# A change to a kernel

A Trainium2 kernel in raw Bass. Each change is traced through the code before it is run; then its result is given, and at the end why.

## The inputs

From the reference program:

~~~python
kernel_name = 'mk_conv_preact_d2_conv_nchw384_r2_38612b'
~~~

The reference program's inputs, by name, type and shape:

~~~text
x: float32 [4, 192, 32, 32]
L0_conv_ln_w: float32 [48]
L0_conv_ln_b: float32 [48]
L0_conv_w_qkv: float32 [80, 48]
L0_conv_bn1_g: float32 [80]
L0_conv_bn1_b: float32 [80]
L0_conv_bn1_m: float32 [80]
L0_conv_bn1_v: float32 [80]
L0_conv_w_proj: float32 [192, 192]
L0_conv_bn2_g: float32 [192]
L0_conv_bn2_b: float32 [192]
L0_conv_bn2_m: float32 [192]
L0_conv_bn2_v: float32 [192]
L1_conv_temperature: float32 [8, 1, 1]
L1_conv_qkv_w: float32 [576, 192]
L1_conv_proj_w: float32 [192, 192]
L1_conv_proj_b: float32 [192]
L1_conv_dw1_w: float32 [192, 192, 1, 1]
L1_conv_dw1_b: float32 [192]
L1_conv_dw2_w: float32 [192, 1, 3, 3]
L1_conv_dw2_b: float32 [192]
L1_conv_cp_in_w: float32 [32, 192, 1, 1]
L1_conv_cp_in_b: float32 [32]
L1_conv_ci1_w: float32 [32, 32, 1, 1]
L1_conv_ci1_b: float32 [32]
L1_conv_ci2a_w: float32 [32, 1, 3, 3]
L1_conv_ci2a_b: float32 [32]
L1_conv_ci2b_w: float32 [32, 1, 7, 7]
L1_conv_ci2b_b: float32 [32]
L1_conv_ci2c_w: float32 [32, 32, 1, 1]
L1_conv_ci2c_b: float32 [32]
L1_conv_cp_out_w: float32 [192, 32, 1, 1]
L1_conv_cp_out_b: float32 [192]
L1_conv_sp_in_w: float32 [96, 192, 1, 1]
L1_conv_sp_in_b: float32 [96]
L1_conv_sp_dw_w: float32 [96, 1, 3, 3]
L1_conv_sp_dw_b: float32 [96]
L1_conv_sp_out_w: float32 [192, 48, 1, 1]
L1_conv_sp_out_b: float32 [192]
~~~

## The kernel

This version passes the check below. Parts that the changes do not touch are left out, as marked.

~~~python
from contextlib import ExitStack
import numpy as np
import concourse.bass as bass
from concourse import mybir
F32 = mybir.dt.float32
F32R = mybir.dt.float32r
ALU = mybir.AluOpType
ACT = mybir.ActivationFunctionType
AX_X = mybir.AxisListType.X
B, C, HH, WW = 4, 192, 32, 32
N = HH * WW
P = 128
CH = C // 2
GROUP = C // 32
PD, QK = 48, 16
QKV = 2 * QK + PD
NKT = N // P
HB = N // 2
QB = N // 4
# ... lines 20 to 25 left out
SP2 = 64
SPN = SP2 + PD
CB = C - P
# ... lines 29 to 67 left out
    def of(self, b):
        return self.sems[self.slot[b]]
class Tiles:
    pass
def build(nc, x, params, out):
    with ExitStack() as ctx:
        def sb(name, shape, dt=F32, on=ctx):
            return on.enter_context(nc.sbuf_tensor(name, shape, dt))
        def psum(name, shape):
            return ctx.enter_context(nc.psum_tensor(name, shape, F32))
        def sem(name):
            return ctx.enter_context(nc.semaphore(name))
# ... lines 80 to 84 left out
        def chainf(name, *counts):
            return chain(name, SLOTF, TURNF, counts)
# ... lines 87 to 89 left out
        psB = psum("psB", [P, N])
# ... lines 91 to 94 left out
        def par(name):
            parts, off, cols = AT[name]
            return wt[0:parts, off:off + cols]
# ... lines 98 to 102 left out
        ident, ones = par("ident"), par("ones")
# ... lines 104 to 135 left out
        wq = sb("wq", [P, 2, 2 * C])
# ... lines 137 to 149 left out
        xs = [sb(f"x_{b}", [P, 3, HB]) for b in range(B)]
# ... lines 151 to 161 left out
        stats = [[stat_tiles(i, b) for b in range(B)] for i in range(2)]
        def block1_tiles(i, on):
# ... lines 164 to 171 left out
            t.ks = sb(f"ks_{i}", [P, N], F32R, on=on)
            t.vt = sb(f"vt_{i}", [P, NKT, SP2], on=on)
# ... lines 174 to 176 left out
            t.pT = [sb(f"pT{j}_{i}", [P, N], on=on) for j in range(2)]
# ... lines 178 to 180 left out
        def front_tiles():
            t = Tiles()
# ... lines 183 to 192 stand in the diff
            t.rq = sb("rq", [CH, 2])
            t.smx = sb("smx", [CH, 2])
            t.ssum = sb("ssum", [CH, 2])
            t.srec = sb("srec", [CH, 2])
            t.nrm = sb("nrm", [CH, 4])
            t.rn = sb("rn", [CH, 4])
            t.F = [psB[:, 0:HB], psB[:, HB:N]]
# ... lines 200 to 228 left out
        one, back = [], []
        with ExitStack() as early:
            one.append(block1_tiles(0, early))
        front = front_tiles()
# ... lines 233 to 238 left out
        front.cpA = sb("cpA", [P, PW, PW])
        front.cpB = sb("cpB", [P, BH, PW])
# ... lines 241 to 244 left out
        one[0].scoreT_ps, one[1].scoreT_ps = psR, psA
        one[0].cen_ps, one[1].cen_ps = psR[:, 0:HB], psA[:, 0:HB]
        one[0].row_ps, one[1].row_ps = psR[:, HB:N], psO
        one[0].max_ps, one[1].max_ps = psR, psA
        one[0].den_ps, one[1].den_ps = psR[:, 0:HB], psA[:, 0:HB]
        one[0].y_ps, one[1].y_ps = psR, psA
        one[0].yB_ps, one[1].yB_ps = psS, psO
        one[0].gm_ps, one[1].gm_ps = (psS, psS), (psO, psO)
        one[0].o_ps, one[1].o_ps = psS, psO
        back[0].R = [psR[:, 0:HB], psR[:, HB:N], psS[:]]
        back[1].R = [psA[:, 0:HB], psA[:, HB:N], psO[:]]
        TAIL = (2, 0, 1)
        s_w1, s_w2, s_w3 = sem("params1_loaded"), sem("params2_loaded"), sem("block2_params_loaded")
        s_vec = sem("channel_vectors_loaded")
        s_one = sem("slot1_constants")
        s_gm = sem("group_matrices_spread")
        s_zf = sem("front_borders_zeroed")
        s_zb = [sem(f"back_borders_zeroed_{i}") for i in range(2)]
        s_gav = sem("group_matrices_loaded")
        s_mem, s_fill = sem("vector_constants"), sem("pool_constants")
# ... lines 265 to 270 stand in the diff
        gav0, xc_s, var_s, rbp_s, qkp_s, mx_s, tm_s = chain1("block1_products", 1, 1, 1, 1, 3, NKT, 1)
        st_s, = chain1("scores_t", NKT)
# ... lines 273 to 278 left out
        xa_s, sq_s, rb_s, qk_s, qm_s, ex_s, oc_s = chain1("block1_scalar_steps", 2, 1, 1, 2, 2, NKT, 1)
        xm_s, = chain1("relu_normed", 2)
        grr0, rT_s, grr1 = chain1("block1_rstd", 1, 1, 1)
        gst, gav_s, gmm, grr = (gst0, gst1), (gav0, gav1), (gmm0, gmm1), (grr0, grr1)
        (xtp_s, gp_s, tup_s, sc_s, kn_s, kr_s, at_s, mp_s) = chainf("front_products", 3, 2, 2, 1, 1, 1, 1, 3)
# ... lines 284 to 290 stand in the diff
        rn_s, = chainf("inverse_norms", 1)
        tpd_s, = chain2("t_shifted_copies", 32)
        ud_s, = chain2("ci2a_shifted_copies", 48)
        X_s, = chainf("normed2", 2)
        c1_s, = chainf("conv1_products", 2)
        spi_s, spo_s = chain2("spatial_products", 2, 2)
        cv_s, = chainf("conv2_steps", 16)
        dv_s, gu_s = chain2("spatial_vector_steps", 8, 2)
        ce_s, = chainf("conv1_padded", 5)
        cf_s, = chainf("conv2_first_tap", 2)
        spe_s, df_s, gl_s, th_s = chain2("spatial_scalar_steps", 2, 1, 2, 3)
        s_out = [sem(f"out_stored_{b}") for b in range(B)]
        bn1 = par("bn1")
# ... lines 304 to 307 left out
        def rows(n):
            return slice(n * CB, (n + 1) * CB)
        def packed(g):
            return slice(g * SP2, g * SP2 + 2 + 3 * QK)
# ... lines 312 to 318 stand in the diff
            def twice(src):
                return src.unsqueeze(0).broadcast_to([2] + list(src.shape))
# ... lines 321 to 325 left out
            def load_x(b):
                xb = x[b].rearrange("h c n -> (h c) n")
                sp.dma_start(wide(xs[b]), xb[0:P, :]).then_inc(x_in[b][0], 16)
                for n in range(2):
                    sp.dma_start(xs[b][rows(n), 2, :], xb[P:C, n * HB:(n + 1) * HB]).then_inc(x_in[b][1], 16)
# ... lines 331 to 334 left out
            def load_biases():
                bias = dram("row_dw1_b")[CH:CH + 1, :].rearrange("o c -> c o")
                sp.dma_start(bdw1[:, 0:1], bias[0:P, :]).then_inc(s_w3, 16)
                sp.dma_start(bdw1[:, 1:2], twice(bias[P:C, :])).then_inc(s_w3, 16)
                bias = dram("row_cp_in_b")[CH:CH + 1, :].rearrange("o c -> c o")
                sp.dma_start(bcp[:],
                             bias.unsqueeze(0).broadcast_to([4, C6, 1])).then_inc(s_w3, 16)
# ... lines 342 to 355 left out
            def store(c):
                ob = out[c].rearrange("h c n -> (h c) n")
                for n in range(2):
                    sp.wait_ge(*oo_s(c, n + 1))
                    sp.dma_start(ob[0:P, n * HB:(n + 1) * HB], xs[c][:, n, :]).then_inc(s_out[c], 16)
# ... lines 361 to 368 stand in the diff
            for i in range(2, B):
                load_x(i)
# ... lines 371 to 386 left out
        def _(pe):
            mm = nc.tensor.matmul
            def columns(o, w, x, start=True, stop=True):
                half = o.shape[0] // 2
                for j in range(2):
                    p = slice(j * half, (j + 1) * half) if o.shape[0] == P else slice(j * SP2, min((j + 1) * SP2, o.shape[0]))
                    last = mm(o[p], w[:, p], x, start=start, stop=stop, skip_group_check=True)
                return last
            def setup_ln():
                pe.wait_ge(s_w1, 16)
                pe.wait_ge(s_ln, 2)
                mm(psA[0:QKV, 0:PD + 1], par("wqkvT"), lnmat[:], start=True, stop=True).then_inc(s_pe, 1)
# ... lines 399 to 404 left out
            def setup_bias():
                pe.wait_ge(s_ln, 4)
                pe.wait_ge(*gmm[0](0, 1))
# ... lines 408 to 410 left out
            def setup2():
# ... lines 412 to 421 left out
                mm(psA[:, N - 8:N - 7], par("ci2cT_rep"), par("b_ci2b"), start=True, stop=True).then_inc(s_pe, 1)
# ... lines 423 to 433 left out
            def group_means(i, b):
                s, ps = stats[i][b], one[SLOT1[b]].gm_ps[i]
                if i == 0 and b == 0:
                    pe.wait_ge(s_gm, 1)
                if i == 0 and TURN1[b]:
                    pe.wait_ge(*x2_s(b - 1, 2))
                    pe.wait_ge(*gmm[1](b - 1, 1))
                pe.wait_ge(*gst[i](b, 6))
                o = ps[:, 0:24].rearrange("p (v s k) -> p v s k", v=2, s=2)
                for v in range(2):
                    columns(o[:, v, :, 0:4], gav[:, 0, v, :], s.mv[:, :, 0:4])
                    last = columns(o[:, v, :, 4:6], gav[:, 1, v, :], s.mv[:, :, 4:6])
                last.then_inc(gav_s[i].of(b), 1)
# ... lines 447 to 452 stand in the diff
            def pixel_var(b):
                s = one[SLOT1[b]]
                pe.wait_ge(*sq_s(b, 1))
                for t in range(4):
                    last = columns(s.row_ps[:, 2 * t:2 * t + 2], s.sq[:, t * P:(t + 1) * P], par("mean_rows"))
                last.then_inc(var_s.of(b), 1)
            def spread(s, ps):
                for t in range(4):
                    for n in range(2):
                        last = mm(ps[rows(n), t * P:(t + 1) * P],
                                  s.rT[:, 2 * t + n:2 * t + n + 1].broadcast_to([P, SP2]), ident,
# ... lines 464 to 575 left out
            def conv1_a(c):
                if c == 0:
                    pe.wait_ge(s_zf, n_zf)
                    pe.wait_ge(s_su2, 8)
                    pe.wait_ge(*nm_s(1, NKT))
                else:
                    pe.wait_ge(*mce_s(c - 1, 3))
# ... lines 583 to 591 left out
            def conv1_last(c):
# ... lines 593 to 595 left out
                columns(front.F[0], wc1B[:, P:2 * P], pair[c % 2].X[:, 2, :], start=False).then_inc(c1_s.of(c), 1)
# ... lines 597 to 601 left out
            def gram_x(c):
# ... lines 603 to 606 left out
                for k in range(NKT):
                    last = mm(front.F[1][rows(k % 2), 0:C], front.xT[:, k, P:C], front.xT[:, k, :],
                              start=(k < 2), stop=(k >= NKT - 2))
                last.then_inc(gp_s.of(c), 1)
            def gram_w(c):
                pe.wait_ge(*ge_s(c, 2))
                for k in range(2):
                    last = columns(front.F[0][:, 0:2 * C], front.gram[:, k, 0:P], wq[:, k, :], k == 0, k == 1)
                last.then_inc(tup_s.of(c), 1)
                for k in range(2):
                    last = mm(front.F[1][rows(k), 0:2 * C], front.gram[:, k, P:C], wq[:, k, :], start=True, stop=True)
                last.then_inc(tup_s.of(c), 1)
            def head_scores(c):
# ... lines 620 to 627 stand in the diff
                flat = front.xT[:].rearrange("p t c -> p (t c)")
                for k in range(4):
                    for v in range(2):
# ... lines 631 to 647 stand in the diff
                wv = par2("wv")
                for h in range(2):
                    last = columns(front.F[0][:, h * C:(h + 1) * C], front.att[:, h * CH:h * CH + P], wv[:, h, :])
                last.then_inc(mp_s.of(c), 1)
                for h in range(2):
                    columns(front.F[1][:, h * CH:(h + 1) * CH], wv[:, h, 0:P], front.attT[:, h, :])
                for n in range(2):
                    for h in range(2):
                        last = mm(front.F[1][rows(n), C + h * CH:C + (h + 1) * CH], wv[:, h, P:C], front.attT[:, h, :],
                                  start=True, stop=True)
                last.then_inc(mp_s.of(c), 1)
            def t_weights(c):
                pe.wait_ge(*mae_s(c, 1))
# ... lines 661 to 668 left out
            def t_product(c):
                t = back[SLOT2[c]]
                pe.wait_ge(s_zb[SLOT2[c]], n_zb)
# ... lines 672 to 674 left out
                pe.wait_ge(*mce_s(c, 3))
# ... lines 676 to 682 left out
            def ci1_product(c):
                t = back[SLOT2[c]]
                pe.wait_ge(*t4_s(c, 1))
                columns(t.R[0][:, 0:1], par("w_ci1"), t.tsum[:]).then_inc(cip_s.of(c), 1)
# ... lines 687 to 779 left out
            def proj2_a(c):
# ... lines 781 to 783 left out
                for n in range(2):
                    columns(t.R[TAIL[n]], wph[:, 0:P], t.uu[:, n, :], stop=False)
            def proj2_b(c):
                t = back[SLOT2[c]]
                for n in range(2):
                    last = mm(t.R[TAIL[n]], wphB[rows(n), 0:P], t.uu[rows(n), 2, :], start=False, stop=True, skip_group_check=True)
                last.then_inc(op_s.of(c), 1)
            def proj2_last(c):
                t = back[SLOT2[c]]
                pe.wait_ge(*zz_s(c, 3))
                pe.wait_ge(*ae_s(c, 3))
                ps = t.R[TAIL[2]]
# ... lines 796 to 801 stand in the diff
                mm(bank[:, 0:QB], ident, wt[:, 0:QB], start=True, stop=True)
            def fill_scores():
                fill(psB[:, HB:N])
# ... lines 805 to 807 left out
            def fill_first():
                fill(psR[:, HB:N])
            def fill_last():
# ... lines 811 to 816 stand in the diff
            group_means(0, 0)
            keep_warm()
# ... lines 819 to 950 left out
            center(2)
            pixel_var(2)
# ... lines 953 to 963 stand in the diff
            v_product(2)
# ... lines 965 to 1006 left out
            map_mean(0)
# ... lines 1008 to 1014 stand in the diff
            attended_a(0)
# ... lines 1016 to 1018 left out
            attended_last_b(0)
# ... lines 1020 to 1026 stand in the diff
            group_means(1, 2)
            attn_weights(1)
# ... lines 1029 to 1084 left out
            pv(3, 4)
            scores_t(3, 6)
# ... lines 1087 to 1093 stand in the diff
            denominators(3)
            denominator_rows(3)
            proj2_last(1)
# ... lines 1097 to 1103 stand in the diff
            fill_last()
            fill_last()
# ... lines 1106 to 1131 left out
            ci2b(2, 3)
            sp_out_a(2)
# ... lines 1134 to 1143 stand in the diff
            t_product(3)
            fill_end()
# ... lines 1146 to 1184 left out
        def _(dve):
            v = nc.vector
            def setup_zeros():
                v.memset(gav[:], 0.0).then_inc(s_mem, 1)
# ... lines 1189 to 1312 left out
            def channel_stats(i, b, k):
# ... lines 1314 to 1317 left out
                v.bn_stats(stats[i][b].st6[:, 2 * k:2 * k + 2, :], xs[b][:, k, :]).then_inc(gst[i].of(b), 1)
            def moments(i, b):
# ... lines 1320 to 1322 left out
                v.tensor_tensor(s.msq[:], s.st6[:, :, 1], s.st6[:, :, 1], ALU.mult).then_inc(g.of(b), 1)
                dve.wait_ge(*g(b, 5))
                v.scalar_tensor_tensor(s.mv[:, 1, :], s.st6[:, :, 2], 2.0 / HB, s.msq[:],
                                       ALU.mult, ALU.add).then_inc(g.of(b), 1)
            def group_stats(i, b):
                s, g, ps = stats[i][b], gmm[i], one[SLOT1[b]].gm_ps[i]
                dve.wait_ge(*gav_s[i](b, 1))
                v.tensor_reduce(s.gm[:], ps[:, 0:24].rearrange("p (v s k) -> p v s k", v=2, s=2),
                                AX_X, ALU.add).then_inc(g.of(b), 1)
                dve.wait_ge(*g(b, 1))
                v.tensor_tensor(s.gsq[:], s.gm[:, :, 0], s.gm[:, :, 0], ALU.mult).then_inc(g.of(b), 1)
                dve.wait_ge(*g(b, 2))
                v.scalar_tensor_tensor(s.gvar[:], s.gm[:, :, 1], EPS, s.gsq[:],
                                       ALU.add, ALU.subtract).then_inc(g.of(b), 1)
            def group_shift(i, b):
# ... lines 1338 to 1343 stand in the diff
                v.tensor_scalar(s.pv8[:], s.row_ps[:, 0:NKT], EPS, None, ALU.add).then_inc(pv_s.of(b), 1)
            def layer_norm(b):
                s = one[SLOT1[b]]
                if b < 2:
                    dve.wait_ge(s_fill, 2)
                dve.wait_ge(*rb_s(b, 1))
                v.tensor_tensor(s.xn[0:SPN, :], s.cen_ps[0:SPN, :], s.rb[:], ALU.mult).then_inc(xn_s.of(b), 1)
            def q_low(b):
                s = one[SLOT1[b]]
                dve.wait_ge(*qk_s(b, 1))
                v.scalar_tensor_tensor(s.qs[:], q_ps[b], bkq[:, 1:2], s.qs[:].bitcast(F32),
                                       ALU.add, ALU.subtract).then_inc(ql_s.of(b), 1)
            def k_low(b):
                s = one[SLOT1[b]]
                dve.wait_ge(*qk_s(b, 2))
                v.scalar_tensor_tensor(s.ks[:], k_ps[:], bkq[:, 0:1], s.ks[:].bitcast(F32),
                                       ALU.add, ALU.subtract).then_inc(ql_s.of(b), 1)
            def v_copy(b):
                s = one[SLOT1[b]]
                if b == 0:
                    dve.wait_ge(s_mem, 5)
# ... lines 1365 to 1367 left out
                v.tensor_copy(s.vt[:, :, 0:PD + 1].rearrange("p (n t) c -> p t n c", n=2),
                              s.o_ps[:, 0:NKT * (PD + 1)].rearrange("p (t n c) -> p t n c", t=4, n=2)).then_inc(vt_s.of(b), 1)
            def row_max(b, j):
                s = one[SLOT1[b]]
                dve.wait_ge(*mx_s(b, j + 1))
                if b < 2:
                    t = j // 2 + 4 * (j % 2)
                    v.tensor_reduce(s.nm[:, t:t + 1], score_ps[b][j % 2][:], AX_X, ALU.max, negate=True).then_inc(nm_s.of(b), 1)
                else:
                    v.tensor_reduce(s.nmp[:, j % 2, j // 2:NKT:4], psA[:].rearrange("p (g n) -> p g n", g=2), AX_X, ALU.max,
                                    negate=True).then_inc(nm_s.of(b), 1)
# ... lines 1379 to 1392 left out
            def attn_relu(b):
# ... lines 1394 to 1396 left out
                for n in range(2):
                    p = slice(n * SP2, n * SP2 + PD)
                    v.scalar_tensor_tensor(s.xm[0:PD, n, :], s.osb[p, :], 0.0, s.row_ps[p, :],
                                           ALU.max, ALU.mult).then_inc(xo_s.of(b), 1)
            def block1_out(b, k):
                s = one[SLOT1[b]]
                dve.wait_ge(*(y_s, yb_s)[k](b, 1))
                if k == 0:
                    v.scalar_tensor_tensor(wide(xs[b]), s.y_ps[:], bias2[:, 0:1], wide(xs[b]),
                                           ALU.add, ALU.add).then_inc(x2_s.of(b), 1)
                else:
                    v.scalar_tensor_tensor(xs[b][:, 2, :], s.yB_ps[:, 0:HB], bias2[:, 1:2], xs[b][:, 2, :],
                                           ALU.add, ALU.add).then_inc(x2_s.of(b), 1)
            def normed(c):
                s = stats[1][c]
                dve.wait_ge(*gmm[1](c, 4))
                if c >= 2:
                    dve.wait_ge(*ap_s(c - 2, 1))
                v.tensor_scalar(wide(pair[c % 2].X), wide(xs[c]), s.gr[:, 0:1], s.gb[:, 0:1],
                                ALU.mult, ALU.add).then_inc(X_s.of(c), 1)
            def gram_copy(c, k):
                dve.wait_ge(*gp_s(c, k + 1))
# ... lines 1419 to 1425 stand in the diff
            def inverse_norms(c):
                dve.wait_ge(*rn_s(c, 1))
                for h in range(2):
                    v.tensor_scalar(front.dk[:, h, :], ident[0:CH, 0:CH], front.rn[:, 2 + h:3 + h], None,
# ... lines 1430 to 1452 stand in the diff
                v.tensor_copy(front.wma[:], front.F[0][0:CH, 0:2 * C].rearrange("p (h c) -> p h c", h=2)).then_inc(mae_s.of(c), 1)
            def copy_wmc(c):
                dve.wait_ge(*mp_s(c, 3))
                v.tensor_copy(pair[c % 2].wmc[:, 0, :], front.F[0][:, 0:C6]).then_inc(mce_s.of(c), 1)
                for n in range(2):
                    v.tensor_copy(pair[c % 2].wmc[rows(n), 1 + n, :], front.F[0][rows(n), C6:2 * C6]).then_inc(mce_s.of(c), 1)
            def pad_t(c):
# ... lines 1460 to 1462 left out
                for q in (2, 3):
                    p = slice(q * C6, (q + 1) * C6)
                    v.tensor_scalar(img[0:C6, 1 + 8 * q:9 + 8 * q, 1:1 + WW],
                                    t.R[0][p, 0:QB].rearrange("p (y x) -> p y x", x=WW), bcp[p, 0:1], None,
                                    ALU.add).then_inc(tpc_s.of(c), 1)
            def ci1_scale(c):
                t = back[SLOT2[c]]
                dve.wait_ge(*cip_s(c, 1))
                v.tensor_scalar(t.ci1[:, 2:3], t.R[0][:, 0:1], 1.0 / N, par("b_ci1"), ALU.mult, ALU.add).then_inc(ci_s.of(c), 1)
            def ci1_weights(c):
                t = back[SLOT2[c]]
                dve.wait_ge(s_mem, 5)
                dve.wait_ge(*ci_s(c, 1))
                v.tensor_scalar(t.ci1[:, 0:2], parity[:], t.ci1[:, 2:3], None, ALU.mult).then_inc(ci_s.of(c), 1)
                dve.wait_ge(*ci_s(c, 2))
                for k in (2, 0, 1):
                    v.tensor_scalar(t.wco[:, k, :], par("wcoT"), t.ci1[:, k:k + 1], None,
                                    ALU.mult).then_inc(ci_s.of(c), 1)
# ... lines 1481 to 1485 left out
            def gate_one(c):
                t = back[SLOT2[c]]
                dve.wait_ge(*gt_s(c, 2))
                v.tensor_scalar(t.gate2[:], t.gate[:], 1.0, None, ALU.add).then_inc(g2_s.of(c), 1)
# ... lines 1490 to 1499 left out
            def sp_conv(c, k):
# ... lines 1501 to 1508 left out
                v.scalar_tensor_tensor(acc, t.spp[:, dy:dy + HH, dx:dx + WW], par("w_spdw")[:, tap:tap + 1], acc,
                                       ALU.mult, ALU.add).then_inc(dv_s.of(c), 1)
            def gelu_product(c, n):
# ... lines 1512 to 1514 left out
                v.tensor_tensor(t.gmul[n * SP2:n * SP2 + PD, :], t.gl[SP2:SPN, px], t.dd[SP2:SPN, px],
                                ALU.mult).then_inc(gu_s.of(c), 1)
            def gate_attended(c, k):
# ... lines 1518 to 1520 left out
                v.scalar_tensor_tensor(t.uu[:, k, :], t.th[:, k, :], 1.0, t.uu[:, k, :],
                                       ALU.add, ALU.mult).then_inc(uu_s.of(c), 1)
            def merge(c, k):
# ... lines 1524 to 1527 left out
                v.scalar_tensor_tensor(t.uu[:, k, :], pair[c % 2].cx[:, k, :], t.gate2[:, k // 2:k // 2 + 1], t.uu[:, k, :],
                                       ALU.mult, ALU.add).then_inc(zz_s.of(c), 1)
            def result(c, k):
                t = back[SLOT2[c]]
                dve.wait_ge(*(op_s, opb_s)[k // 2](c, 1))
                v.scalar_tensor_tensor(xs[c][:, k, :], t.R[TAIL[k]], b_pr[:, k // 2, :], xs[c][:, k, :],
                                       ALU.add, ALU.add).then_inc(oo_s.of(c), 1)
# ... lines 1535 to 1541 left out
            moments(0, 0)
            channel_stats(0, 1, 0)
# ... lines 1544 to 1549 stand in the diff
            setup_weights()
            pixel_var(0)
# ... lines 1552 to 1868 left out
        def _(act):
            a = nc.scalar.activation
            ID = ACT.Identity
            def load_small():
                act.wait_ge(s_mem, 1)
# ... lines 1874 to 1877 left out
                act.dma_start(rawb[:], params[P - CH:CH, off:off + cols].unsqueeze(0).broadcast_to([2, CB, cols])).then_inc(s_vec, 16)
                act.dma_start(bn2h[:].rearrange("p f h -> p (f h)"), dram("bn2")[0:CH, :]).then_inc(s_vec, 16)
            def setup_ln():
                act.wait_ge(s_w1, 16)
                a(lnmat[:, PD:PD + 1], par("ln_b"), ID).then_inc(s_ln, 1)
            def zero(o, done):
                one_col = ident[0:o.shape[0], 0:1]
                for _ in o.shape[2:]:
                    one_col = one_col.unsqueeze(1)
                a(o, one_col.broadcast_to(list(o.shape)), ID, scale=0.0).then_inc(done, 1)
            def zero_front(k):
                e = PW - 1
                if k == 0:
                    act.wait_ge(s_w1, 16)
# ... lines 1892 to 1898 stand in the diff
                up = t.up[:].rearrange("p (y x) -> p y x", x=UW)
                e, far = PW - 1, UW - 9
# ... lines 1901 to 1905 left out
            def normed1(b):
                s, g = one[SLOT1[b]], stats[0][b]
                if b == 0:
                    act.wait_ge(s_mem, 4)
# ... lines 1910 to 1918 stand in the diff
                a(s.sq[:], s.cen_ps[0:SPN, :], ACT.Square).then_inc(sq_s.of(b), 1)
            def relu_normed(b, k):
                s, g = one[SLOT1[b]], stats[0][b]
                act.wait_ge(*gmm[0](b, 4))
                o, i = ((wide(s.xm), wide(xs[b])), (s.xm[:, 2, :], xs[b][:, 2, :]))[k]
                a(o, i, ACT.Relu, bias=g.gb[:, k:k + 1], scale=g.gr[:, k:k + 1]).then_inc(xm_s.of(b), 1)
            def rstd_copy(b):
                s = one[SLOT1[b]]
                act.wait_ge(*rbp_s(b, 1))
                a(s.rb[:], s.row_ps[0:SPN, :], ACT.Copy).then_inc(rb_s.of(b), 1)
            def q_high(b):
# ... lines 1930 to 1933 left out
                a(s.qs[:], q_ps[b], ID, bias=mkb[:, 1:2], scale=marks[:, 2:3]).then_inc(qk_s.of(b), 1)
            def k_high(b):
                s = one[SLOT1[b]]
                act.wait_ge(*qkp_s(b, 2))
                a(s.ks[:], k_ps[:], ID, bias=mkb[:, 0:1], scale=marks[:, 1:2]).then_inc(qk_s.of(b), 1)
            def max_copy(b):
                s = one[SLOT1[b]]
                act.wait_ge(*tm_s(b, 1))
                for g in range(2):
                    a(s.qs[g * SP2:g * SP2 + 2, :], s.max_ps[0:2, g * HB:(g + 1) * HB], ACT.Copy).then_inc(qm_s.of(b), 1)
            def exps(b, t):
# ... lines 1945 to 1948 left out
                a(s.pT[t % 2][:], s.scoreT_ps[:], ACT.Exp).then_inc(ex_s.of(b), 1)
            def attn_out(b):
                s = one[SLOT1[b]]
                act.wait_ge(*pvd_s(b, NKT))
                a(s.osb[:], s.o_ps[:], ACT.Copy).then_inc(oc_s.of(b), 1)
            def normed2(c):
                s = stats[1][c]
                act.wait_ge(*gmm[1](c, 4))
                if c >= 2:
                    act.wait_ge(*apb_s(c - 2, 1))
                a(pair[c % 2].X[:, 2, :], xs[c][:, 2, :], ID, bias=s.gb[:, 1:2], scale=s.gr[:, 1:2]).then_inc(X_s.of(c), 1)
            def pad_conv1(c, k):
# ... lines 1961 to 1964 left out
                if k < 2:
                    a(front.cpA[:, 1 + 16 * k:17 + 16 * k, 1:1 + WW], img, ID, bias=bdw1[:, 0:1]).then_inc(ce_s.of(c), 1)
                    return
                a(front.cpB[:, 1:17, 1:1 + WW], img, ID, bias=bdw1[:, 1:2]).then_inc(ce_s.of(c), 1)
                a(front.cpB[0:CB, 17:18, 1:1 + WW], img[CB:P, 0:1, :], ID, bias=bdw1[CB:P, 1:2]).then_inc(ce_s.of(c), 1)
                a(front.cpB[CB:P, 0:1, 1:1 + WW], img[0:CB, 15:16, :], ID, bias=bdw1[0:CB, 1:2]).then_inc(ce_s.of(c), 1)
            def conv2_first(c, k):
# ... lines 1972 to 1976 left out
                a(acc, img, ID, bias=b_dw2[:, k, :], scale=dw2w[:, k, 0:1]).then_inc(cf_s.of(c), 1)
            def copy_xT(c, k):
                act.wait_ge(*xtp_s(c, k + 1))
                ps = front.F[(1, 0, 1)[k]]
# ... lines 1981 to 1985 left out
                    i = ps.rearrange("p (t n c) -> p t n c", t=4, n=2)
# ... lines 1987 to 2000 stand in the diff
                a(front.attT, front.F[1][0:CH, 0:2 * CH].rearrange("p (h c) -> p h c", h=2), ACT.Copy).then_inc(ate_s.of(c), 1)
            def copy_wmt(c):
                act.wait_ge(*mp_s(c, 2))
                a(pair[c % 2].wmt[:], front.F[1][:, 0:C], ACT.Copy).then_inc(mte_s.of(c), 1)
                a(pair[c % 2].wmtB[:, 0:P], front.F[1][:, C:C + P], ACT.Copy).then_inc(mte_s.of(c), 1)
                for n in range(2):
                    a(pair[c % 2].wmtB[rows(n), P + n * CB:P + (n + 1) * CB], front.F[1][rows(n), C + P:2 * C],
                      ACT.Copy).then_inc(mte_s.of(c), 1)
            def pad_t(c):
# ... lines 2010 to 2012 left out
                for q in range(2):
                    p = slice(q * C6, (q + 1) * C6)
                    a(img[0:C6, 1 + 8 * q:9 + 8 * q, 1:1 + WW],
                      t.R[0][p, 0:QB].rearrange("p (y x) -> p y x", x=WW), ID, bias=bcp[p, :]).then_inc(tpa_s.of(c), 1)
            def copy_t(c):
# ... lines 2018 to 2020 left out
                a(t.t4[:], t.R[0][:, 0:QB], ID, bias=bcp[:], accum_out=t.tsum[:]).then_inc(t4_s.of(c), 1)
            def pad_ci2a(c):
# ... lines 2023 to 2025 left out
                for q in range(4):
                    p0 = q * C6
                    a(img[0:C6, 9 + 8 * q:17 + 8 * q, 9:9 + WW],
                      t.R[0][p0:p0 + C6, 0:QB].rearrange("p (y x) -> p y x", x=WW), ID,
                      bias=par("b_ci2a")[p0:p0 + C6, :]).then_inc(ue_s.of(c), 1)
            def channel_gate(c):
                t = back[SLOT2[c]]
                act.wait_ge(*cm_s(c, 1))
                for k in range(2):
                    a(t.gate[:, k:k + 1], t.R[0][:, k:k + 1], ACT.Tanh, bias=hbias[:, k, 1:2],
                      scale=0.5 / N).then_inc(gt_s.of(c), 1)
            def pad_sp(c, n):
                t = back[SLOT2[c]]
                act.wait_ge(*spi_s(c, n + 1))
                a(t.spp[:, 1 + 16 * n:17 + 16 * n, 1:1 + WW],
                  t.R[1 + n][0:SPN, :].rearrange("p (y x) -> p y x", x=WW), ID,
                  bias=par("b_spi")).then_inc(spe_s.of(c), 1)
            def sp_first(c):
                t = back[SLOT2[c]]
                act.wait_ge(*spe_s(c, 2))
                a(t.dd[:].rearrange("p (y x) -> p y x", x=WW), t.spp[:, 0:HH, 0:WW], ID, bias=par("b_spdw"),
                  scale=par("w_spdw")[:, 0:1]).then_inc(df_s.of(c), 1)
# ... lines 2048 to 2051 left out
            def spatial_tanh(c, k):
                t = back[SLOT2[c]]
                act.wait_ge(*spo_s(c, k // 2 + 1))
                a(t.th[:, k, :], t.R[(1, 2, 1)[k]], ACT.Tanh, scale=0.5,
                  bias=hbias[:, k // 2, 0:1]).then_inc(th_s.of(c), 1)
            def attended_bias(c, k):
                t = back[SLOT2[c]]
                act.wait_ge(*(ap_s, apb_s)[k // 2](c, 1))
                a(t.uu[:, k, :], t.R[TAIL[k]], ID, bias=b_cp[:, k // 2, :]).then_inc(ae_s.of(c), 1)
# ... lines 2061 to 2101 left out
            zero_back(0, 3)
            exps(1, 4)
# ... lines 2104 to 2109 stand in the diff
            attn_out(1)
            zero_back(0, 4)
# ... lines 2112 to 2121 left out
            copy_xT(0, 1)
            copy_xT(0, 2)
# ... lines 2124 to 2132 stand in the diff
            pad_sp(0, 0)
            pad_sp(0, 1)
# ... lines 2135 to 2147 left out
            relu_normed(2, 0)
            pad_ci2a(0)
# ... lines 2150 to 2155 stand in the diff
            exps(2, 2)
            exps(2, 3)
            exps(2, 4)
            gelu(0, 0)
            gelu(0, 1)
            exps(2, 5)
            exps(2, 6)
            channel_gate(0)
            spatial_tanh(0, 0)
# ... lines 2165 to 2171 stand in the diff
            attended_bias(0, 0)
            attended_bias(0, 1)
# ... lines 2174 to 2193 left out
            q_high(3)
            k_high(3)
# ... lines 2196 to 2201 stand in the diff
            spatial_tanh(1, 0)
            spatial_tanh(1, 1)
# ... lines 2204 to 2213 left out
            exps(3, 4)
            relu_normed(3, 1)
# ... lines 2216 to 2222 stand in the diff
            pad_sp(2, 0)
            pad_sp(2, 1)
# ... lines 2225 to 2243 left out
            zero_back(1, 6)
            pad_ci2a(2)
# ... lines 2246 to 2257 stand in the diff
            copy_attT(3)
            sp_first(3)
# ... lines 2260 to 2278 left out
        def _(pool):
# ... lines 2280 to 2283 left out
            def setup_ln():
                g.memset(mhalf[:], -0.5).then_inc(s_fill, 1)
                pool.wait_ge(s_fill, 3)
                pool.wait_ge(s_su, 1)
                rsqrt(isd1[:], var1[:]).then_inc(s_isd, 1)
            def setup_fill():
                for i in range(2):
                    last = g.memset(one[i].xn[:], 1.0)
                last.then_inc(s_fill, 1)
                for tile in (wp2B, wc1B, wphB):
                    last = g.memset(tile[:, P:2 * P], 0.0)
                last.then_inc(s_fill, 1)
# ... lines 2296 to 2329 left out
def constants():
# ... lines 2331 to 2336 left out
    for n in range(2):
        rows = slice(n * SP2, n * SP2 + PD)
# ... lines 2339 to 2407 left out
~~~

## The check

Each version is built for the chip and then run in the instruction-level simulator with its race detector on. The run must end, and the outputs must be finite and agree with the reference within bounds. A version can fail by a data race, a semaphore race, a deadlock, NaN or inf, wrong values, a read of memory that it has not written, or a refusal by the build. The simulator fills memory that was never written with NaN and refuses most reads of bytes that still belong to an earlier tile. The race detector takes semaphore waits and drains, with what follows from them, as order. Queue order serves between TensorE's matmuls and transposes, except in the row-tile case below; on another engine it does not order a compute instruction's write after an earlier compute instruction's read, whatever the distance. It also counts as data races, when nothing orders them, two engines on one PSUM bank and 32-partition quadrant, reads included; two matmuls from different row tiles of one tiling mode into one bank and quadrant; and two Pool instructions in which different Q7 cores both read or both write the same 16 partitions, the cores being counted from each operand's start partition. A wait on an engine's compute instruction covers its earlier compute instructions. Most reads of SBUF or PSUM bytes last written under another tensor's name are refused, padding included.

## Change 1, to the kernel above

~~~diff
--- before.py
+++ after.py
@@ -183,10 +183,13 @@
             t.xT = sb("xT", [P, NKT, C])
             t.prd = t.xT[:].rearrange("p t c -> p (t c)")[:, 0:4 * C].rearrange("p (v c) -> p v c", v=2)
             t.gram = sb("gram", [P, 2, C])
-            t.tu = sb("tu", [P, 2, 2 * C])
+            t.tu = sb("tu", [P, 2, 2 * C + CB // 2])
             t.dk = sb("dk", [CH, 2, CH])
-            t.rk = sb("rk", [CH, 2, CH])
-            t.se = sb("se", [CH, 2, CH])
+            t.st = sb("st", [CH, 2 * CH + CB // 2])
+            t.sc = sb("sc", [CH, 2, CH])
+            t.ds = sb("ds", [CH, 2, CH])
+            t.sx = sb("se", [CH, 2 * CH + CB // 2])
+            t.se = t.sx[:, 0:2 * CH].rearrange("p (h c) -> p h c", h=2)
             t.att = sb("attT", [CH, 2 * CH + CB // 2])
             t.attT = t.att[:, 0:2 * CH].rearrange("p (h c) -> p h c", h=2)
             t.wma = sb("wma", [CH, 2, C])
@@ -265,6 +268,7 @@
         s_isd = sem("setup_rsqrt")
         s_ln = sem("lnmat_ready")
         s_mark = sem("row_marks")
+        s_xa0 = sem("first_image_half_normed")
         s_pe = sem("setup_products")
         s_su, s_su2 = sem("setup_vector_steps"), sem("setup2_vector_steps")
         x_in = [[sem(f"x_in_{h}_{b}") for h in range(2)] for b in range(B)]
@@ -284,7 +288,7 @@
         (tt_s, cip_s, ca_s, cb_s, cm_s, ap_s, op_s) = chain2("back_products", 1, 1, 1, 1, 1, 1, 1)
         apb_s, = chain2("attended_last_channels", 1)
         opb_s, = chain2("proj2_last_channels", 1)
-        (ge_s, prd_s, nrm_s, dk_s, sm_s, mae_s, mce_s) = chainf("front_vector_steps", 2, 1, 1, 2, 8, 1, 3)
+        (ge_s, prd_s, nrm_s, dk_s, sm_s, mae_s, mce_s) = chainf("front_vector_steps", 2, 1, 1, 2, 7, 1, 3)
         (tpc_s, ci_s, pr_s, g2_s, uu_s, zz_s, oo_s) = chain2("back_vector_steps", 2, 5, 1, 1, 3, 3, 3)
         (xte_s, tue_s, rk_s, se_s, ate_s, mte_s) = chainf("front_scalar_steps", 3, 2, 1, 2, 1, 4)
         (tpa_s, t4_s, ue_s, gt_s, ae_s) = chain2("back_scalar_steps", 2, 1, 4, 2, 3)
@@ -312,7 +316,7 @@
         def thirds(t):
             return t.rearrange("p (g r) -> p g r", g=2)[:, :, 2:2 + 3 * QK].rearrange("p g (j c) -> p g j c", j=3)
         n_vec, n_w3 = 16 * 4, 16 * 12
-        n_zf, n_zb = 9, 9
+        n_zf, n_zb = 12, 9
         block = ctx.enter_context(nc.Block())
         @block.sync
         def _(sp):
@@ -361,8 +365,8 @@
                 sp.wait_ge(*oo_s(c, 3))
                 for n in range(2):
                     sp.dma_start(ob[P:C, n * HB:(n + 1) * HB], xs[c][rows(n), 2, :]).then_inc(s_out[c], 16)
+            load_x(0)
             sp.dma_start(wt[:, 0:N1], params[:, 0:N1]).then_inc(s_w1, 16)
-            load_x(0)
             load_x(1)
             sp.dma_start(wt[:, N1:N2], params[:, N1:N2]).then_inc(s_w2, 16)
             load_blocks()
@@ -447,6 +451,8 @@
             def center(b):
                 s = one[SLOT1[b]]
                 pe.wait_ge(*xa_s(b, 2))
+                if b == 0:
+                    pe.wait_ge(s_xa0, 1)
                 if b == 1:
                     pe.wait_ge(*ql_s(0, 2))
                 columns(s.cen_ps[0:SPN, :], par("center"), s.xa[:]).then_inc(xc_s.of(b), 1)
@@ -620,8 +626,8 @@
                 pe.wait_ge(*tue_s(c, 2))
                 for h in range(2):
                     for k in range(2):
-                        last = columns(front.F[0][:, h * CH:(h + 1) * CH], front.tu[:, k, h * CH:h * CH + P],
-                                       wq[:, k, C + h * CH:C + (h + 1) * CH], k == 0, k == 1)
+                        last = columns(front.F[0][:, h * CH:(h + 1) * CH], front.tu[:, k, C + h * CH:C + h * CH + P],
+                                       wq[:, k, h * CH:(h + 1) * CH], k == 0, k == 1)
                 last.then_inc(sc_s.of(c), 1)
             def norms(c):
                 pe.wait_ge(*prd_s(c, 1))
@@ -631,17 +637,16 @@
                         o = 2 * C * v + k * CH
                         last = columns(front.F[1][:, k:k + 1], flat[:, o:o + P], ones[:, 0:1], v == 0, v == 1)
                 last.then_inc(kn_s.of(c), 1)
-            def k_norm_rows(c):
+            def k_scaled(c):
                 pe.wait_ge(*dk_s(c, 2))
+                pe.wait_ge(*rk_s(c, 1))
                 for h in range(2):
-                    for j in range(2):
-                        last = mm(front.F[1][rows(j), h * CH:(h + 1) * CH], ones[0:CH, 0:SP2], front.dk[:, h, :],
-                                  start=True, stop=True)
+                    last = columns(front.F[1][:, h * CH:(h + 1) * CH], front.st[:, h * CH:h * CH + P], front.dk[:, h, :])
                 last.then_inc(kr_s.of(c), 1)
-            def transpose_attn(c):
-                pe.wait_ge(*sm_s(c, 8))
+            def divided_attn(c):
+                pe.wait_ge(*sm_s(c, 7))
                 for h in range(2):
-                    last = nc.tensor.transpose(front.F[1][0:CH, h * CH:(h + 1) * CH], front.se[:, h, :], ident[0:CH, 0:CH])
+                    last = columns(front.F[1][:, h * CH:(h + 1) * CH], front.sx[:, h * CH:h * CH + P], front.ds[:, h, :])
                 last.then_inc(at_s.of(c), 1)
             def attn_weights(c):
                 pe.wait_ge(*ate_s(c, 1))
@@ -796,6 +801,10 @@
                 for n in range(2):
                     mm(ps[rows(n), :], wph[:, P:C], t.uu[:, n, :], start=True, stop=False, skip_group_check=True)
                 columns(ps, wphB[:, P:2 * P], t.uu[:, 2, :], False).then_inc(opb_s.of(c), 1)
+            def warm_up(k):
+                if k == 0:
+                    pe.wait_ge(s_fill, 1)
+                mm(psB[:, HB:N][:, 0:QB], one[0].xn[:, 0:P], one[0].xn[:, 0:QB], start=True, stop=True)
             def keep_warm():
                 mm(psB[:, HB:N][:, 0:QB], ident, wt[:, 0:QB], start=True, stop=True)
             def fill(bank):
@@ -811,6 +820,13 @@
                 fill(psA[:, HB:N])
             def fill_end():
                 fill(psB[:, 0:HB])
+            warm_up(0)
+            warm_up(1)
+            warm_up(2)
+            warm_up(3)
+            warm_up(4)
+            warm_up(5)
+            warm_up(6)
             setup_ln()
             keep_warm()
             keep_warm()
@@ -953,11 +969,11 @@
             head_scores(0)
             norms(0)
             rstd_rows(2)
-            k_norm_rows(0)
+            k_scaled(0)
             q_product(2)
             sp_in_a(0)
             sp_in_b(0)
-            transpose_attn(0)
+            divided_attn(0)
             attn_weights(0)
             t_weights(0)
             k_product(2)
@@ -1008,7 +1024,7 @@
             pv(2, 5)
             scores_t(2, 7)
             pv(2, 6)
-            k_norm_rows(1)
+            k_scaled(1)
             pv(2, 7)
             sp_out_b(0)
             denominators(2)
@@ -1020,7 +1036,7 @@
             proj1_a(2)
             proj1_b(2)
             proj1_last(2)
-            transpose_attn(1)
+            divided_attn(1)
             proj2_a(0)
             proj2_b(0)
             proj2_last(0)
@@ -1087,7 +1103,7 @@
             pv(3, 5)
             scores_t(3, 7)
             pv(3, 6)
-            k_norm_rows(2)
+            k_scaled(2)
             pv(3, 7)
             proj2_a(1)
             proj2_b(1)
@@ -1097,7 +1113,7 @@
             proj1_a(3)
             proj1_b(3)
             proj1_last(3)
-            transpose_attn(2)
+            divided_attn(2)
             sp_in_a(2)
             sp_in_b(2)
             group_means(1, 3)
@@ -1134,10 +1150,10 @@
             ci2b(2, 4)
             ci2b(2, 5)
             ci2b(2, 6)
-            k_norm_rows(3)
+            k_scaled(3)
             sp_in_a(3)
             sp_in_b(3)
-            transpose_attn(3)
+            divided_attn(3)
             attn_weights(3)
             t_weights(3)
             map_mean(2)
@@ -1338,6 +1354,12 @@
                 s = stats[i][b]
                 dve.wait_ge(*grr[i](b, 1))
                 v.scalar_tensor_tensor(s.gb[:], s.gm[:, :, 0], -1.0, s.gr[:], ALU.mult, ALU.mult).then_inc(gmm[i].of(b), 1)
+            def normed1_half():
+                s, g = one[0], stats[0][0]
+                dve.wait_ge(*gmm[0](0, 4))
+                dve.wait_ge(s_mem, 3)
+                v.tensor_scalar(s.xa[SP2:SPN, :], xs[0][0:PD, 1, :], g.gr[0:PD, 0:1], g.gb[0:PD, 0:1],
+                                ALU.mult, ALU.add).then_inc(s_xa0, 1)
             def pixel_var(b):
                 s = one[SLOT1[b]]
                 dve.wait_ge(*var_s(b, 1))
@@ -1419,7 +1441,7 @@
                 v.tensor_copy(front.gram[:, k, :], front.F[k][:, 0:C]).then_inc(ge_s.of(c), 1)
             def times_w(c):
                 dve.wait_ge(*tue_s(c, 2))
-                v.tensor_tensor(front.prd, front.tu[:], wq[:], ALU.mult).then_inc(prd_s.of(c), 1)
+                v.tensor_tensor(front.prd, front.tu[:, :, 0:2 * C], wq[:], ALU.mult).then_inc(prd_s.of(c), 1)
             def clamp_norms(c):
                 dve.wait_ge(*kn_s(c, 1))
                 v.tensor_scalar(front.nrm[:], front.F[1][0:CH, 0:4], 1e-24, None, ALU.max).then_inc(nrm_s.of(c), 1)
@@ -1430,23 +1452,19 @@
                                     ALU.mult).then_inc(dk_s.of(c), 1)
                 v.tensor_tensor(front.rq[:], front.rn[:, 0:2], par("temp"), ALU.mult).then_inc(sm_s.of(c), 1)
             def scaled_scores(c):
-                dve.wait_ge(*rk_s(c, 1))
+                dve.wait_ge(*kr_s(c, 1))
                 dve.wait_ge(*sm_s(c, 1))
-                dve.wait_ge(*sc_s(c, 1))
                 for h in range(2):
-                    v.scalar_tensor_tensor(front.dk[:, h, :], front.F[0][0:CH, h * CH:(h + 1) * CH], front.rq[:, h:h + 1],
-                                           front.rk[:, h, :], ALU.mult, ALU.mult).then_inc(sm_s.of(c), 1)
+                    v.scalar_tensor_tensor(front.sc[:, h, :], front.F[1][0:CH, h * CH:(h + 1) * CH], front.rq[:, h:h + 1],
+                                           par("mask"), ALU.mult, ALU.add).then_inc(sm_s.of(c), 1)
                 dve.wait_ge(*sm_s(c, 3))
-                v.tensor_tensor(front.dk[:], front.dk[:], par("mask").unsqueeze(1).broadcast_to([CH, 2, CH]),
-                                ALU.add).then_inc(sm_s.of(c), 1)
-                dve.wait_ge(*sm_s(c, 4))
-                v.tensor_reduce(front.smx[:], front.dk[:], AX_X, ALU.max, negate=True).then_inc(sm_s.of(c), 1)
+                v.tensor_reduce(front.smx[:], front.sc[:], AX_X, ALU.max, negate=True).then_inc(sm_s.of(c), 1)
             def softmax_divide(c):
                 dve.wait_ge(*se_s(c, 2))
                 v.reciprocal(front.srec[:], front.ssum[:]).then_inc(sm_s.of(c), 1)
-                dve.wait_ge(*sm_s(c, 6))
+                dve.wait_ge(*sm_s(c, 5))
                 for h in range(2):
-                    v.tensor_scalar(front.se[:, h, :], front.se[:, h, :], front.srec[:, h:h + 1], None,
+                    v.tensor_scalar(front.ds[:, h, :], ident[0:CH, 0:CH], front.srec[:, h:h + 1], None,
                                     ALU.mult).then_inc(sm_s.of(c), 1)
             def copy_wma(c):
                 dve.wait_ge(*mp_s(c, 1))
@@ -1544,6 +1562,7 @@
             group_stats(0, 0)
             channel_stats(0, 1, 1)
             group_shift(0, 0)
+            normed1_half()
             channel_stats(0, 1, 2)
             setup_qkv()
             setup_slot1()
@@ -1892,7 +1911,7 @@
                 zero((front.cpA[:, 0:PW:e, :], front.cpA[:, 1:e, 0:PW:e],
                       front.cpB[:, 0:BH:BH - 1, :], front.cpB[:, 1:BH - 1, 0:PW:e],
                       pair[0].wmtB[:, P:2 * P], pair[1].wmtB[:, P:2 * P], pair[0].wmc[:], pair[1].wmc[:],
-                      front.att[:, 2 * CH:])[k], s_zf)
+                      front.att[:, 2 * CH:], front.tu[:, :, 2 * C:], front.st[:, 2 * CH:], front.sx[:, 2 * CH:])[k], s_zf)
             def zero_back(i, k):
                 t = back[i]
                 tp = t.tp[:].rearrange("p (y x) -> p y x", x=PW)
@@ -1910,9 +1929,9 @@
                 elif b == 1:
                     act.wait_ge(s_one, 1)
                 act.wait_ge(*gmm[0](b, 4))
-                for n in range(2):
+                for n in range(2 if b else 1):
                     a(s.xa[n * SP2:n * SP2 + PD, :], xs[b][0:PD, n, :], ID, bias=g.gb[0:PD, 0:1],
-                      scale=g.gr[0:PD, 0:1]).then_inc(xa_s.of(b), 1)
+                      scale=g.gr[0:PD, 0:1]).then_inc(xa_s.of(b), 1 if b else 2)
             def squares(b):
                 s = one[SLOT1[b]]
                 act.wait_ge(*xc_s(b, 1))
@@ -1987,14 +2006,14 @@
                 a(o, i, ACT.Copy).then_inc(xte_s.of(c), 1)
             def copy_tu(c, k):
                 act.wait_ge(*tup_s(c, k + 1))
-                a(front.tu[:, k, :], front.F[k][:, 0:2 * C], ACT.Copy).then_inc(tue_s.of(c), 1)
-            def copy_k_norms(c):
-                act.wait_ge(*kr_s(c, 1))
-                a(front.rk[:], front.F[1][0:CH, 0:2 * CH].rearrange("p (h c) -> p h c", h=2), ACT.Copy).then_inc(rk_s.of(c), 1)
+                a(front.tu[:, k, 0:2 * C], front.F[k][:, 0:2 * C], ACT.Copy).then_inc(tue_s.of(c), 1)
+            def copy_scores(c):
+                act.wait_ge(*sc_s(c, 1))
+                a(front.st[:, 0:2 * CH], front.F[0][0:CH, 0:2 * CH], ACT.Copy).then_inc(rk_s.of(c), 1)
             def head_exps(c):
-                act.wait_ge(*sm_s(c, 5))
+                act.wait_ge(*sm_s(c, 4))
                 for h in range(2):
-                    a(front.se[:, h, :], front.dk[:, h, :], ACT.Exp, bias=front.smx[:, h:h + 1],
+                    a(front.se[:, h, :], front.sc[:, h, :], ACT.Exp, bias=front.smx[:, h:h + 1],
                       accum_out=front.ssum[:, h:h + 1]).then_inc(se_s.of(c), 1)
             def copy_attT(c):
                 act.wait_ge(*at_s(c, 1))
@@ -2104,6 +2123,9 @@
             exps(1, 5)
             zero_front(7)
             zero_front(8)
+            zero_front(9)
+            zero_front(10)
+            zero_front(11)
             exps(1, 6)
             exps(1, 7)
             normed2(0)
@@ -2124,9 +2146,9 @@
             normed1(2)
             copy_tu(0, 0)
             copy_tu(0, 1)
+            copy_scores(0)
             squares(2)
             rstd_copy(2)
-            copy_k_norms(0)
             q_high(2)
             head_exps(0)
             copy_attT(0)
@@ -2150,6 +2172,7 @@
             sp_first(0)
             copy_tu(1, 0)
             copy_tu(1, 1)
+            copy_scores(1)
             max_copy(2)
             exps(2, 0)
             exps(2, 1)
@@ -2165,7 +2188,6 @@
             exps(2, 7)
             attn_out(2)
             spatial_tanh(0, 1)
-            copy_k_norms(1)
             spatial_tanh(0, 2)
             relu_normed(2, 1)
             head_exps(1)
@@ -2196,6 +2218,7 @@
             pad_ci2a(1)
             copy_tu(2, 0)
             copy_tu(2, 1)
+            copy_scores(2)
             relu_normed(3, 0)
             gelu(1, 0)
             gelu(1, 1)
@@ -2216,7 +2239,6 @@
             exps(3, 5)
             exps(3, 6)
             exps(3, 7)
-            copy_k_norms(2)
             attn_out(3)
             head_exps(2)
             copy_attT(2)
@@ -2246,12 +2268,12 @@
             zero_back(1, 7)
             copy_tu(3, 0)
             copy_tu(3, 1)
+            copy_scores(3)
             zero_back(1, 8)
             gelu(2, 0)
             gelu(2, 1)
             spatial_tanh(2, 0)
             spatial_tanh(2, 1)
-            copy_k_norms(3)
             head_exps(3)
             pad_sp(3, 0)
             pad_sp(3, 1)
~~~

### Trace

1. The hunks in order.
- Tiles: `tu` widens to [128, 2, 416] (2C = 384, CB // 2 = 32). `rk` goes. New are `st` and `sx` [96, 224], `sc` and `ds` [96, 2, 96]; `se` becomes a view of `sx`.
- New semaphore `s_xa0`; `sm_s` count 8 to 7; `n_zf` 9 to 12.
- SP: `load_x(0)` moves ahead of the `s_w1` load.
- PE: `center(0)` waits on `s_xa0`; `head_scores` swaps the q and k operands; `k_scaled` and `divided_attn` replace `k_norm_rows` and `transpose_attn`, writing `F[1]`; seven `warm_up` matmuls write `psB[:, 512:768]`.
- DVE: new `normed1_half`; `times_w` slices `tu`; `scaled_scores` and `softmax_divide` are rewritten.
- ACT: three more zero regions; `normed1(0)` writes one half; `copy_scores` replaces `copy_k_norms` and moves earlier; `head_exps` reads `sc`.

2. Counts of `sm_s`. `inverse_norms` gives 1 (`rq`), the two `scalar_tensor_tensor` give 2 and 3, the reduce 4, `reciprocal` 5, the two `ds` writes 6 and 7. The waits are `sm_s(c, 1)` before the two `scalar_tensor_tensor`, `sm_s(c, 3)` before the reduce, `sm_s(c, 4)` in `head_exps`, `sm_s(c, 5)` before `srec` is read, and `sm_s(c, 7)` in `divided_attn`. All match the declared 7. `rk_s` and `kr_s` keep one increment each.

3. Zero regions. The tuple now has 12 entries, indices 0 to 11, and `zero_front(9..11)` add three increments. `conv1_a(0)` waits `s_zf, n_zf` = 12. The calls stand beside `zero_front(8)` and carry no wait of their own, so they close no cycle. `zero` on `tu[:, :, 384:]`, shape [128, 2, 32], gets one `unsqueeze` and a broadcast of equal rank. The place of `conv1_a(0)` in the PE order is left out; the passing `attn_weights` relies on the same wait for the pad of `att`, and `head_scores(0)` consumes the gram of image 0.

4. Reads past the data. `head_scores`, h = 1, reads `tu[:, k, 288:416]`: 288 to 383 from `copy_tu`, 384 to 415 from the zero, inside 416. `k_scaled` and `divided_attn`, h = 1, read columns 96 to 223 of `st` and `sx`; 192 to 223 are the zeroed pads. For h = 0 columns 96 to 127 belong to h = 1 and only fill output partitions 96 to 127, which `scaled_scores` and `copy_attT` skip with `[0:CH]`. All bytes are written under their own names.

5. Values. Before, the score was S[q, k] = sum of `tu[:, q]` times `wq[:, C + k]`. Now `F[0]` holds the sum of `tu[:, C + k]` times `wq[:, q]`, which is S transposed, since `tu` is the symmetric gram times `wq`. `k_scaled` computes `st.T @ dk[h]`, where `dk[h]` is the identity times `rn[:, 2 + h]`: out[q, k] = S[q, k] * rn_k[k]. `scaled_scores` multiplies by `rq` and adds `par("mask")`, [96, 96] by the old broadcast. `divided_attn` computes out[k, q] = se[q, k] * srec[q], the transposed softmax that `copy_attT` expects. Both new products use start and stop true, so a second start in the bank clears bits and leaves finished data.

6. Does `k_scaled` overwrite `F[1]` under a reader? The last earlier readers are `clamp_norms` (DVE, before the `dk` writes, covered by `dk_s(c, 2)`) and `copy_tu(c, 1)` (ACT, before `copy_scores`, covered by `rk_s(c, 1)`). `divided_attn` waits `sm_s(c, 7)`, later than the `scaled_scores` reads. The next `F[0]` write, in `attn_weights`, waits `ate_s`, which is later on ACT than `copy_scores`.

7. Two engines on one bank of `psB`? `copy_scores` reads `F[0]` (bank of columns 0 to 511) while `norms` and `clamp_norms` use `F[1]`. The Trainium skill, PSUM page, states that different banks run clean. One open point: `fill_scores` and `keep_warm` write `psB[:, HB:N]`, which is `F[1]`. Formerly `copy_k_norms` read that bank straight after `k_norm_rows`; now the reader is `scaled_scores` on DVE. Between `k_scaled(c)` and `divided_attn(c)` the printed PE calls for c = 0, 2 and 3 hold no fill; for c = 1 a few lines are left out. `fill_end` writes `F[0]` after `t_product(3)`, long after `copy_scores(3)`.

8. Reuse across images. `copy_scores(c + 1)` rewrites `st` after `sc_s(c + 1, 1)`, a PE instruction later than `k_scaled(c)`. `head_exps(c + 1)` rewrites `sx` after `sm_s(c + 1, 4)`, which follows `kr_s(c + 1, 1)`, later on PE than `divided_attn(c)`. `ds` follows `se_s(c + 1, 2)` on that path. `sc` follows `kr_s`, then `rk_s(c + 1, 1)`, later on ACT than `head_exps(c)`. `dk` follows `rn_s`, `nrm_s` and `kn_s(c + 1)`, after `k_scaled(c)`.

9. Cycles from the moved `copy_scores`. It follows `copy_tu(c, 1)` and needs `head_scores(c)`, which waits only `tue_s(c, 2)`. For c = 0 the PE order is `pixel_var(2)`, `head_scores(0)`. `pixel_var(b)` begins with `pe.wait_ge(*sq_s(b, 1))`, and `sq_s` for image 2 is incremented by `squares(2)` on ACT.

10. The new ACT order is `normed1(2)`, `copy_tu(0, 0)`, `copy_tu(0, 1)`, `copy_scores(0)`, `squares(2)`. `copy_scores(0)` begins with `act.wait_ge(*sc_s(0, 1))`, and only `head_scores(0)` increments it. The PE order has `center(2)`, `pixel_var(2)` at lines 951 and 952, then `head_scores(0)` at line 953, the first context line of that hunk. So PE stands at `sq_s(2, 1)` inside `pixel_var(2)`, ahead of `head_scores(0)`; ACT stands at `sc_s(0, 1)`, ahead of `squares(2)`. `sq_s` and `sc_s` are each one step of a chain whose increments come from a single engine, ACT for `sq_s` and PE for `sc_s`, so no other instruction meets either wait. The closing sentence of step 3 about ordering is unaffected, but the first sentence of step 9 needs this correction: `head_scores(0)` also needs everything ahead of it on the PE queue. Neither engine can advance. In the passing code `squares(2)` followed `copy_tu(0, 1)` directly and the wait on `kr_s` came after `rstd_copy(2)`.

11. Earlier places, met before that point. `warm_up(0)` waits `s_fill, 1`. `setup_fill` increments once after the `xn` memsets and once after the weight pads; Pool's `setup_ln` increments and then waits for 3, so it is the third. All increments come from Pool in queue order, so value 1 means `xn` is filled. `layer_norm(0)` later writes `xn` after `rb_s`, which follows PE work later than the warm-up.

12. `normed1_half` reads `gb` after `gmm[0](0, 4)` and writes `xa[64:112]`; `xs` is covered through the statistics. It waits `s_mem, 3` where ACT waits for 4; which memset touches `xa` is left out. Its inputs all start at partition 0. `normed1(0)` increments `xa_s` by 2 once, meeting `xa_s(0, 2)`. The SP swap keeps separate semaphores. SBUF growth is about 3 KiB per partition at most; the total cannot be formed.

13. Weighing. The cycle of step 10 rests on printed lines and holds on every schedule: PE waits for `squares(2)`, ACT waits for `head_scores(0)`. The `s_mem` count and the space total are only possible faults with deciding lines left out. The forecast is a deadlock at image 0 of the front stage.

Verdict before the run: it deadlocks (chance of passing: 4 in 100).

### Result

The version deadlocked.

~~~text
DeadlockException: Deadlock detected!
simulate(): machine quiescent with 71 timeline(s) still parked — deadlock:
  core 0 I-2328: parked on SemWait { wait: SyncWait { sync_type: semaphore, id: 128, ant_name: Some("block1_products_1"), wait_mode: sem_ge_imm, wait_value: Some(19), wait_reg: None }, receive_overhead_ns: 7 }
  core 0 I-3055: parked on SemWait { wait: SyncWait { sync_type: semaphore, id: 149, ant_name: Some("front_products_0"), wait_mode: sem_ge_imm, wait_value: Some(8), wait_reg: None }, receive_overhead_ns: 8 }
[cut]
~~~

## Trying a fix

Step 10 names it. "front_products_0" at 8 is 3+2+2+1, `sc_s(0, 1)` in `copy_scores(0)`; "block1_products_1" at 19 is 16+3, `var_s(2, 1)`, withheld because `pixel_var(2)` lacks `squares(2)`. Repair: `squares(2)` first. Calls 1 and 2 likely risk the same slip.

~~~diff
--- before.py
+++ after.py
@@ -2147,6 +2147,6 @@
             copy_tu(0, 0)
             copy_tu(0, 1)
+            squares(2)
             copy_scores(0)
-            squares(2)
             rstd_copy(2)
             q_high(2)
@@ -2173,5 +2173,4 @@
             copy_tu(1, 0)
             copy_tu(1, 1)
-            copy_scores(1)
             max_copy(2)
             exps(2, 0)
@@ -2187,4 +2186,5 @@
             spatial_tanh(0, 0)
             exps(2, 7)
+            copy_scores(1)
             attn_out(2)
             spatial_tanh(0, 1)
@@ -2219,5 +2219,4 @@
             copy_tu(2, 0)
             copy_tu(2, 1)
-            copy_scores(2)
             relu_normed(3, 0)
             gelu(1, 0)
@@ -2240,4 +2239,5 @@
             exps(3, 6)
             exps(3, 7)
+            copy_scores(2)
             attn_out(3)
             head_exps(2)
~~~

`squares(2)` frees `pixel_var(2)`, then `head_scores(0)`. Copies 1 and 2 now follow the last exps, yet precede `attn_out`, whose `pv(c + 1, 7)` stands behind `k_scaled(c)`, so neither side closes a cycle. Copy 3 is likely safe: `head_scores(3)` precedes `sp_out_a(2)`, the first PE call that needs `gelu(2, n)`, through `gelu_product`. Counts and space are unchanged. A race or wrong values behind the deadlock, such as `s_mem` at 3, remain the main risk. Chance of passing: 77 in 100.

The patched version passed the check.

The run confirms that the deadlock is gone and that no other fault shows in the check; the patched version was not run on a chip. The first hunk cures the crossed waits. The moves of `copy_scores(1)` and `copy_scores(2)` guess at the left-out places of `head_scores(1)` and `head_scores(2)`, and were not tested alone. Reading 19 as `var_s(2, 1)` also rests on left-out slot lines, and so does calling `sp_out_a(2)` the first PE call that needs `gelu(2, n)`, since its body is left out.

## Why change 1 failed

The rule comes from the code: a wait blocks everything behind it on its queue, so two queues must not each hold a wait ahead of the increment that the other queue's wait needs. Before the change, `squares(2)` followed `copy_tu(0, 1)` directly, with no wait on `head_scores(0)` ahead of it. A chip would hang too (not run): the Trainium skill, "Debugging Trainium Hangs", lists an unsatisfiable set of semaphore waits as a cause of kernel hangs.

The trace in hindsight. The forecast was right, and step 10 decided it. Step 9's "which waits only `tue_s(c, 2)`" missed queue order, as step 10 corrected. Step 3 was wrong to rest the order of the zeroed pads on the `s_zf` wait in `conv1_a(0)`, and to say that `attn_weights` relies on it: `zero_front(8)` to `zero_front(11)` stand ahead of the front-stage copies on ACT, so waits such as `tue_s` and `ate_s` already cover them. Steps 7, 11 and 12 rested in part on left-out lines. The patched version keeps `normed1_half`, the tiles and the fills, so the `s_mem, 3` wait, the space total and the fills into `F[1]` raised nothing in the check. Step 9 tested the moved `copy_scores` for image 0 alone. The patched version leaves `copy_scores(3)` where the change put it, and that place passed; the place the change gave to image 1 was not tried with the first cycle gone.

To carry over. When a call that waits on another engine moves earlier in a raw Bass queue, list the calls it now precedes and check, for every image, whether the other engine waits on one of them, directly or through a third engine, before it reaches the instruction that increments the awaited semaphore.
